# A change to a kernel

A Trainium2 kernel in raw Bass. Each change is traced through the code before it is run; then its result is given, and at the end why.

## The inputs

From the reference program:

~~~python
kernel_name = 'mk_flamingo_gated_d1_seqx_r8_66e871'
~~~

The reference program's inputs, by name, type and shape:

~~~text
x: float32 [8, 256, 128]
ctx_1024: float32 [8, 64, 128]
g_xattn: float32 [1]
g_ffn: float32 [1]
L0_xattn_Wq: float32 [128, 128]
L0_xattn_bq: float32 [128]
L0_xattn_Wk: float32 [128, 128]
L0_xattn_bk: float32 [128]
L0_xattn_Wv: float32 [128, 128]
L0_xattn_bv: float32 [128]
L0_xattn_Wo: float32 [128, 128]
L0_xattn_bo: float32 [128]
L0_ffn_w_router: float32 [128, 8]
L0_ffn_w1: float32 [8, 128, 512]
L0_ffn_b1: float32 [8, 512]
L0_ffn_w2: float32 [8, 512, 128]
L0_ffn_b2: float32 [8, 128]
~~~

## The kernel

This version passes the check below. Parts that the changes do not touch are left out, as marked.

~~~python
import concourse.bass as bass
import numpy as np
from concourse import mybir
from contextlib import ExitStack
F32 = mybir.dt.float32
BF16 = mybir.dt.bfloat16
I32 = mybir.dt.int32
U32 = mybir.dt.uint32
ALU = mybir.AluOpType
ACT = mybir.ActivationFunctionType
AX = mybir.AxisListType
P = 128
B, S, D = 8, 256, 128
N = 64
HEADS = 16
HD = D // HEADS
TOPK = 32
E_N = 8
F = 512
FC = F // P
TILES = B * S // P
PAIRS = HEADS // 2
VW = 2 * HD + 2
SCALE = float(HD) ** -0.5
NEG = -3.0e38
DROP = -float(2 ** 100)
HN = N // 2
HALF = TOPK // 2
DROPPED = P * HEADS * (N - TOPK)
EPS = 1e-5
CHUNKS = 2
CT = TILES // CHUNKS
UNITS = CT + E_N - 1
RING = 4
WW = 2 * F + FC + D
C_ID, C_HM, C_IOTA = 0, 128, 144
C_EDGE = C_IOTA + E_N
C_UPTO = C_EDGE + CT
C_UNIT = C_UPTO + E_N * E_N
C_BEFORE = C_UNIT + UNITS
C_W = C_BEFORE + P
LOOPS = ((4, 8), (10, 14))
FIRST_UNITS = 10
def build(nc, t):
    ctx = ExitStack()
    with ctx:
        def sb(name, shape, dt=F32):
            return ctx.enter_context(nc.sbuf_tensor(name, shape, dt))
        def ps(name, shape):
            return ctx.enter_context(nc.psum_tensor(name, shape, F32))
        def sem(name):
            return ctx.enter_context(nc.semaphore(name))
# ... lines 53 to 83 left out
        q_t = sb("q_t", [P, 2, P])
        s_sb = sb("s_sb", [P, 2, HEADS, N])
        hi = sb("hi", [P, HEADS, HN])
        pairs = sb("pairs", [P, 2 * HEADS, HN])
        rest = sb("rest", [P, 2 * HEADS, HN])
        ranks = sb("ranks", [P, 2 * HEADS, HALF])
        cross = sb("cross", [P, HEADS, HALF])
        limit = sb("limit", [P, HEADS])
        row_max = sb("row_max", [P, 2, HEADS])
        z_sb = sb("z_sb", [P, 2, PAIRS, P])
        drop = sb("drop", [P, 2, HEADS, N], BF16)
        drop_copy = sb("drop_copy", [P, HEADS * N], BF16)
        count = sb("count", [P, 1])
        count_all = sb("count_all", [1, 1], I32)
        work = sb("work", [P, HEADS, N])
        work8 = sb("work8", [P, HEADS, 8])
        drop_id = sb("drop_id", [P, P], BF16)
        p_t = sb("p_t", [P, PAIRS, P])
        rden = sb("rden", [P, HEADS])
        cn = sb("cn", [P, D])
        c_t = sb("c_t", [P, P])
        x1_all = sb("x1_all", [P, TILES, D])
        stats2 = sb("stats2", [P, 6])
        mv2 = sb("mv2", [P, 2])
        rstd2 = sb("rstd2", [P, 3])
        xn2 = sb("xn2", [P, 2, D])
        xn2_all = sb("xn2_all", [P, TILES, D])
        xn2_t = sb("xn2_t", [P, P])
        top8 = sb("top8", [P, 8])
# ... lines 113 to 117 left out
        share = sb("share", [P, 1])
        share_all = sb("share_all", [P, TILES])
        chosen = sb("chosen", [P, TILES, E_N], BF16)
        before = sb("before", [P, P], BF16)
        ones_bf = sb("ones_bf", [P, P], BF16)
# ... lines 123 to 130 left out
        slot = sb("slot", [P, CHUNKS, CT], U32)
# ... lines 132 to 155 left out
        ps_l = ps_att[:, 400:408]
        ps_count = ps_att[0:1, 408:409]
        x_first, x_rest = sem("x_first"), sem("x_rest")
        w_q, w_kv, w_late, w_moe, consts_in = sem("w_q"), sem("w_kv"), sem("w_late"), sem("w_moe"), sem("consts_in")
        consts_set, gate_ready = sem("consts_set"), sem("gate_ready")
        k_mm, k_ready, kb_zero, kb_ready = sem("k_mm"), sem("k_ready"), sem("kb_zero"), sem("kb_ready")
        v_mm, vb_zero, v_ready = sem("v_mm"), sem("vb_zero"), sem("v_ready")
        st1_raw, st1, var1, rsq1, r1 = sem("st1_raw"), sem("st1"), sem("var1"), sem("rsq1"), sem("r1")
        xn_ready, xt_mm, xt_ready, q_mm, q_ready = sem("xn_ready"), sem("xt_mm"), sem("xt_ready"), sem("q_mm"), sem("q_ready")
        s_mm, s_ready = sem("s_mm"), sem("s_ready")
        paired, max_ready, negated = sem("paired"), sem("max_ready"), sem("negated")
        found, removed = sem("found"), sem("removed")
        crossed, limit_ready, drop_ready, z_ready = sem("crossed"), sem("limit_ready"), sem("drop_ready"), sem("z_ready")
        count_ready, count_mm, count_read, drop_ok = sem("count_ready"), sem("count_mm"), sem("count_read"), sem("drop_ok")
        drop_id_set, p_mm, pt_ready = sem("drop_id_set"), sem("p_mm"), sem("pt_ready")
        pv_mm, rden_ready, cn_ready, c_mm, ct_ready, o_mm = sem("pv_mm"), sem("rden_ready"), sem("cn_ready"), sem("c_mm"), sem("ct_ready"), sem("o_mm")
        x1_ready = sem("x1_ready")
        st2_raw, st2, var2, rsq2, r2 = sem("st2_raw"), sem("st2"), sem("var2"), sem("rsq2"), sem("r2")
        xn2_kept = sem("xn2_kept")
        xn2_ready, x2_mm, x2_ready, l_mm = sem("xn2_ready"), sem("x2_mm"), sem("x2_ready"), sem("l_mm")
        top_ready, dl_ready, el_ready, idx_ready = sem("top_ready"), sem("dl_ready"), sem("el_ready"), sem("idx_ready")
        share_a, idxf_ready, share_ready, chosen_ready = sem("share_a"), sem("idxf_ready"), sem("share_ready"), sem("chosen_ready")
        rank_mm, plan = sem("rank_mm"), sem("plan")
        slot_ready, expert_ready, scattered, cleared = sem("slot_ready"), sem("expert_ready"), sem("scattered"), sem("cleared")
        zeros_set, before_set = sem("zeros_set"), sem("before_set")
        w_in = [sem(f"w_in{i}") for i in range(RING)]
        xs_in = [sem(f"xs_in{i}") for i in range(RING)]
        xs_mm, xs_ready, h_mm, h_ready, y_mm, y_ready = (sem("xs_mm"), sem("xs_ready"), sem("h_mm"), sem("h_ready"),
                                                        sem("y_mm"), sem("y_ready"))
        y_out, y_in, out_ready, stored = sem("y_out"), sem("y_in"), sem("out_ready"), sem("stored")
        block = ctx.enter_context(nc.Block())
        class Unit:
            def __init__(self, chunk, j, slot, turn):
                self.chunk, self.j, self.slot = chunk, j, slot
                self.n = j + chunk * UNITS
                self.uses = turn + 1 + chunk * len(range(slot, UNITS, RING))
        def run(step_of, first, last):
            def go(eng):
                def peeled(k):
                    j = 2 * (k - FIRST_UNITS)
                    js = range(j, UNITS if k == TILES else j + 2) if FIRST_UNITS <= k <= TILES else ()
                    step_of(k, k % 2, k, k // 2, [Unit(0, j, j % RING, j // RING) for j in js])
                k = first
                for a, b in LOOPS:
                    for k in range(k, min(a, last)):
                        peeled(k)
                    with eng.Fori(a // 2, b // 2) as i:
                        for par in range(2):
                            slots = range(2 * par, 2 * par + 2) if a >= FIRST_UNITS else ()
                            step_of(i * 2 + par, par, None, i,
                                    [Unit(0, i * 4 - 2 * FIRST_UNITS + u, u, i - FIRST_UNITS // 2) for u in slots])
                    k = b
                for k in range(k, last):
                    peeled(k)
            return go
        def second_chunk(eng, unit_of, last=UNITS):
            turns = last // RING
            with eng.Fori(0, turns) as i:
                for u in range(RING):
                    unit_of(Unit(1, i * RING + u, u, i))
            for j in range(turns * RING, last):
                unit_of(Unit(1, j, j % RING, j // RING))
        def has(k, lag):
            return k is None or 0 <= k - lag < TILES
        def later(k, lag, n):
            return k is None or k - lag >= n
        @block.sync
        def _(sp):
            sp.dma_start(x_all[:, 0:2, :], t["x"][:, 0:2, :]).then_inc(x_first, 16)
            sp.dma_start(const[:], t["const"]).then_inc(consts_in, 16)
            sp.dma_start(wq[:], t["wq"]).then_inc(w_q, 16)
            sp.dma_start(bq[:], t["bq"]).then_inc(w_q, 16)
            sp.dma_start(x_all[:, 2:TILES, :], t["x"][:, 2:TILES, :]).then_inc(x_rest, 16)
            sp.wait_ge(zeros_set, 1)
            for ch in range(CHUNKS):
                sp.dma_start(t["xs"][ch].rearrange("(j p) d -> p j d", p=P),
                             zeros[:].unsqueeze(1).to_broadcast([P, UNITS, D])).then_inc(cleared, 16)
            def load(u):
                e = sp.value_load(expert[0:1, u.chunk, bass.ds(u.j, 1)], min_val=0, max_val=E_N - 1)
                sp.dma_start(w_ring[:, u.slot, :], t["w"][bass.ds(e, 1), :, :].rearrange("a p n -> (a p) n")
                             ).then_inc(w_in[u.slot], 16)
                sp.dma_start(xs_ring[:, u.slot, :], t["xs"][u.chunk][bass.ds(u.j * P, P), :]).then_inc(xs_in[u.slot], 16)
            def store_then_load(u, more):
                sp.wait_ge(y_ready, u.n + 3)
                sp.dma_start(t["ys"][u.chunk][bass.ds(u.j * P, P), :],
                             y_all[:, bass.ds(u.j, 1), :].rearrange("p a d -> p (a d)")).then_inc(y_out, 16)
                if more:
                    load(Unit(u.chunk, u.j + RING, u.slot, 0))
            def first_loads(ch):
                sp.wait_ge(expert_ready, ch + 1)
                sp.wait_ge(scattered, 16 * CT * (ch + 1))
                for j in range(RING):
                    load(Unit(ch, j, j, 0))
            first_loads(0)
            with sp.Fori(LOOPS[1][0] // 2, LOOPS[1][1] // 2) as i:
                for u in range(RING):
                    store_then_load(Unit(0, i * RING - 2 * FIRST_UNITS + u, u, 0), True)
            for j in range(2 * (LOOPS[1][1] - FIRST_UNITS), UNITS):
                store_then_load(Unit(0, j, j % RING, 0), j + RING < UNITS)
            first_loads(1)
            turns = (UNITS - RING) // RING
            with sp.Fori(0, turns) as i:
                for u in range(RING):
                    store_then_load(Unit(1, i * RING + u, u, 0), True)
            for j in range(turns * RING, UNITS):
                store_then_load(Unit(1, j, j % RING, 0), j + RING < UNITS)
            for ch in range(CHUNKS):
                for tt in range(CT):
                    sp.wait_ge(out_ready, ch * CT + tt + 1)
                    sp.dma_start(t["out"][:, ch * CT + tt, :], o_sb[:, ch, tt, :]).then_inc(stored, 16)
            sp.wait_ge(stored, 16 * TILES)
        @block.gpsimd
        def _(pool):
# ... lines 269 to 280 left out
            def rsqrt(st_sem, var_sem, rsq_sem, r_sem, mv_, r_, n):
                pool.wait_ge(st_sem, n + 1)
                pool.nop(nofuse=True)
                nc.gpsimd.tensor_scalar(r_[:, 2:3], mv_[:, 1:2], EPS, None, ALU.add).then_inc(var_sem, 1)
                pool.wait_ge(var_sem, n + 1)
                nc.gpsimd.tensor_tensor(r_[:, 0:1], r_[:, 2:3], half_neg[:], ALU.pow).then_inc(rsq_sem, 1)
                pool.wait_ge(rsq_sem, n + 1)
                pool.nop(nofuse=True)
                nc.gpsimd.tensor_scalar(r_[:, 1:2], mv_[:, 0:1], r_[:, 0:1], -1.0, ALU.mult, ALU.mult).then_inc(r_sem, 1)
            def spread_keys(b):
                nc.gpsimd.tensor_tensor(kb[:, b, :, :], k_t[:, b, :].unsqueeze(1).to_broadcast([P, HEADS, N]),
                                        head_mask.unsqueeze(2).to_broadcast([P, HEADS, N]),
                                        ALU.mult).then_inc(kb_ready, 1)
            def scatter(ch):
                pool.wait_ge(cleared, 16 * CHUNKS)
                pool.wait_ge(slot_ready, ch + 1)
                pool.wait_ge(xn2_kept, CT * (ch + 1))
                for tt in range(CT):
                    nc.gpsimd.indirect_dma_start(
                        t["xs"][ch], bass.IndirectOffsetOnAxis(slot[:, ch, tt:tt + 1], 0),
                        xn2_all[:, ch * CT + tt, :], None).then_inc(scattered, 16)
            def gather(ch):
                pool.wait_ge(y_out, 16 * UNITS * (ch + 1))
                for tt in range(CT):
                    nc.gpsimd.indirect_dma_start(
                        y_back[:, ch, tt, :], None, t["ys"][ch],
                        bass.IndirectOffsetOnAxis(slot[:, ch, tt:tt + 1], 0)).then_inc(y_in, 16)
            def step(k, par, kk, half, units):
                if kk == -2:
                    pool.wait_ge(k_ready, 1)
                    spread_keys(0)
                if has(kk, 0):
                    pool.wait_ge(max_ready, k + 1)
                    if later(kk, 0, 2):
                        pool.wait_ge(p_mm, k - 1)
                    nc.gpsimd.tensor_tensor(z_sb[:, par].rearrange("p j (h n) -> p (j h) n", h=2), s_sb[:, par],
                                            row_max[:, par].unsqueeze(2).to_broadcast([P, HEADS, N]),
                                            ALU.subtract).then_inc(z_ready, 1)
                if has(kk, 2):
                    pool.wait_ge(xn2_ready, k - 1)
                    nc.gpsimd.tensor_copy(xn2_all[:, bass.ds(k - 2, 1), :].rearrange("p a d -> p (a d)"), xn2[:, par, :]
                                          ).then_inc(xn2_kept, 1)
                if has(kk, -2):
                    rsqrt(st1, var1, rsq1, r1, mv[:, par, :], rstd[:, par, :], k + 2)
                if kk == -2:
                    for b in range(1, B):
                        spread_keys(b)
                if has(kk, 1):
                    rsqrt(st2, var2, rsq2, r2, mv2[:], rstd2[:], k - 1)
                if kk == CT + 1:
                    scatter(0)
            run(step, -2, TILES + 2)(pool)
            gather(0)
            scatter(1)
            gather(1)
        @block.scalar
        def _(act):
            act.dma_start(wk[:], t["wk"]).then_inc(w_kv, 16)
            act.dma_start(ctx_t[:], t["ctx"]).then_inc(w_kv, 16)
            act.dma_start(bk[:], t["bk"]).then_inc(w_kv, 16)
            act.dma_start(wv[:], t["wv"]).then_inc(w_kv, 16)
            act.dma_start(bv_row[:], t["bv"]).then_inc(w_kv, 16)
            act.dma_start(gates[:], t["gates"]).then_inc(w_late, 16)
# ... lines 344 to 346 left out
            for free_two in (xs_ready, h_ready, y_ready):
                act.sem_inc(free_two, 2)
            def norm(xin, r_, out, r_sem, n, out_sem):
                act.wait_ge(r_sem, n + 1)
                nc.scalar.activation(out, xin, ACT.Identity, scale=r_[:, 0:1], bias=r_[:, 1:2]).then_inc(out_sem, 1)
            def unit_rows(u):
                act.wait_ge(xs_mm, u.n + 1)
                act.wait_ge(h_mm, u.n + 1)
                nc.scalar.activation(xs_t[:, u.slot % 2, :], ps_xs, ACT.Copy).then_inc(xs_ready, 1)
            def unit_hidden(u):
                act.wait_ge(h_mm, u.n + 3)
                act.wait_ge(y_mm, u.n + 1)
                for c in range(FC):
                    last = nc.scalar.activation(h_t[:, u.slot % 2, c, :], ps_h[u.slot % 2][:, c, :], ACT.Relu,
                                                bias=w_ring[:, u.slot, 2 * F + c:2 * F + c + 1])
                last.then_inc(h_ready, 1)
            def unit_out(u):
                act.wait_ge(y_mm, u.n + 3)
                nc.scalar.activation(y_all[:, bass.ds(u.j, 1), :].rearrange("p a d -> p (a d)"), ps_y[u.slot % 2], ACT.Copy
                                     ).then_inc(y_ready, 1)
            def step(k, par, kk, half, units):
                nxt = (par + 1) % 2
                sel, att, rou = has(kk, 0), has(kk, 1), has(kk, 2)
                u = units + [None] * (3 - len(units))
                if att:
                    act.wait_ge(drop_ready, k)
                    if later(kk, 1, 1):
                        act.wait_ge(count_mm, k - 1)
                    nc.scalar.activation(drop_copy[:], drop[:, nxt].rearrange("p h n -> p (h n)"), ACT.Copy,
                                         accum_out=count[:]).then_inc(count_ready, 1)
                if rou:
                    if later(kk, 2, 1):
                        act.wait_ge(xn2_kept, k - 2)
                    norm(x1_all[:, bass.ds(k - 2, 1), :], rstd2, xn2[:, par, :], r2, k - 2, xn2_ready)
                if sel:
                    act.wait_ge(paired, 2 * k + 1)
                    if later(kk, 0, 1):
                        act.wait_ge(found, 4 * k)
                    nc.scalar.activation(pairs[:, HEADS:2 * HEADS, :], hi[:], ACT.Copy, scale=-1.0).then_inc(negated, 1)
                if rou:
                    act.wait_ge(x2_mm, k - 1)
                    nc.scalar.activation(xn2_t[:], ps_x2, ACT.Copy).then_inc(x2_ready, 1)
                if u[0]:
                    unit_rows(u[0])
                    unit_hidden(u[0])
                if rou:
                    act.wait_ge(dl_ready, k - 1)
                    nc.scalar.activation(el[:], dl[:], ACT.Exp, accum_out=esum[:]).then_inc(el_ready, 1)
                if att:
                    act.wait_ge(p_mm, k)
                    if later(kk, 1, 1):
                        act.wait_ge(pv_mm, k - 1)
                    nc.scalar.activation(p_t[:], ps_p, ACT.Exp, scale=SCALE).then_inc(pt_ready, 1)
                if u[1]:
                    unit_rows(u[1])
                if has(kk, -1):
                    act.wait_ge(s_mm, k + 2)
                    if later(kk, -1, 2):
                        act.wait_ge(z_ready, k)
                        act.wait_ge(drop_ok, k)
                    nc.scalar.activation(s_sb[:, nxt], ps_s[:], ACT.Copy).then_inc(s_ready, 1)
                if att:
                    act.wait_ge(c_mm, k)
                    if later(kk, 1, 1):
                        act.wait_ge(o_mm, k - 1)
                    nc.scalar.activation(c_t[:], ps_c, ACT.Copy).then_inc(ct_ready, 1)
                if u[1]:
                    unit_hidden(u[1])
# ... lines 415 to 421 left out
                if u[2]:
                    unit_out(u[2])
                if has(kk, -2):
                    norm(x_all[:, bass.ds(k + 2, 1), :], rstd[:, par, :], xn[:, par, :], r1, k + 2, xn_ready)
                    act.wait_ge(xt_mm, k + 3)
                    nc.scalar.activation(xn_t[:, par, :], ps_xt, ACT.Copy).then_inc(xt_ready, 1)
                    if kk == -2:
                        act.wait_ge(w_q, 32)
                    act.wait_ge(q_mm, k + 3)
                    nc.scalar.activation(q_t[:, par, :], ps_q, ACT.Identity, bias=bq[:]).then_inc(q_ready, 1)
                if kk == -2:
                    act.wait_ge(v_mm, 1)
                    act.wait_ge(vb_zero, 3)
                    for hh in range(2):
                        rows = slice(64 * hh, 64 * hh + 64)
                        src = ps_p[rows, :, :].rearrange("p b (j h d) -> p b j h d", h=2, d=HD)[:, :, :, hh, :]
                        nc.scalar.activation(vb[rows, :, :, hh * HD:hh * HD + HD], src, ACT.Copy).then_inc(v_ready, 1)
                    act.wait_ge(w_late, 64)
                    nc.scalar.activation(tg[:], gates[:], ACT.Tanh).then_inc(gate_ready, 1)
            act.wait_ge(w_kv, 80)
            act.wait_ge(k_mm, 1)
            nc.scalar.activation(k_t[:], ps_s[:, 0:8, :], ACT.Identity, bias=bk[:]).then_inc(k_ready, 1)
            run(step, -2, TILES + 2)(act)
            act.wait_ge(y_out, 16 * UNITS)
            def unit(u):
                unit_rows(u)
                unit_hidden(u)
                unit_out(u)
            second_chunk(act, unit)
        @block.vector
        def _(dve):
            def find(k, r, side):
                src = rest if r else pairs
                for g in range(side * HEADS, side * HEADS + HEADS):
                    last = nc.vector.max(ranks[:, g, 8 * r:8 * r + 8], src[:, g, :])
                last.then_inc(found, 1)
            def remove(k, side):
                dve.wait_ge(found, 4 * k + 1 + side)
                dve.nop(nofuse=True)
                for g in range(side * HEADS, side * HEADS + HEADS):
                    last = nc.vector.match_replace(rest[:, g, :], ranks[:, g, 0:8], pairs[:, g, :], NEG)
                last.then_inc(removed, 1)
            def drop_exactly(par):
                dve.drain()
                nc.vector.tensor_copy(work[:], s_sb[:, par])
                with dve.Fori(0, TOPK // 8):
                    dve.drain()
                    for h in range(HEADS):
                        nc.vector.max(work8[:, h, :], work[:, h, :])
                    dve.drain()
                    for h in range(HEADS):
                        nc.vector.match_replace(work[:, h, :], work8[:, h, :], work[:, h, :], NEG)
                dve.drain()
                nc.vector.tensor_scalar(drop[:, par], work[:], NEG, None, ALU.is_gt)
                dve.drain()
            def check_ties(k, par, kk):
                if not has(kk, 1):
                    return
                nxt = (par + 1) % 2
                dve.wait_ge(count_mm, k)
                nc.vector.tensor_copy(count_all[:], ps_count).then_inc(count_read, 1)
                dve.wait_ge(count_read, k)
                dve.nop(nofuse=True)
                dve.reg_load(left_out, count_all[:])
                with dve.If_ne(left_out, DROPPED):
                    drop_exactly(nxt)
                dve.drain().then_inc(drop_ok, 1)
            def dispatch(ch):
                p0 = 10 * ch + 1
                dve.wait_ge(rank_mm, ch + 1)
                nc.vector.tensor_tensor(full[:], ps_total.unsqueeze(2).to_broadcast([P, E_N, CT]),
                                        edges.unsqueeze(1).to_broadcast([P, E_N, CT]), ALU.is_gt).then_inc(plan, 1)
                dve.wait_ge(plan, p0)
                nc.vector.tensor_reduce(n_units[:], full[:], AX.X, ALU.add).then_inc(plan, 1)
                dve.wait_ge(plan, p0 + 1)
                nc.vector.tensor_tensor(upto[:], n_units[:].unsqueeze(1).to_broadcast([P, E_N, E_N]),
                                        upto_mask.rearrange("p (a b) -> p a b", b=E_N), ALU.mult).then_inc(plan, 1)
                dve.wait_ge(plan, p0 + 2)
                nc.vector.tensor_reduce(last_unit[:], upto[:], AX.X, ALU.add).then_inc(plan, 1)
                dve.wait_ge(plan, p0 + 3)
                nc.vector.tensor_tensor(first_unit[:], last_unit[:], n_units[:], ALU.subtract).then_inc(plan, 1)
                dve.wait_ge(plan, p0 + 4)
                nc.vector.scalar_tensor_tensor(place[:], first_unit[:].unsqueeze(1).to_broadcast([P, CT, E_N]), float(P),
                                               ps_rank, ALU.mult, ALU.add).then_inc(plan, 1)
                dve.wait_ge(plan, p0 + 5)
                nc.vector.tensor_tensor(place_own[:], place[:], chosen[:, ch * CT:ch * CT + CT, :], ALU.mult).then_inc(plan, 1)
                dve.wait_ge(plan, p0 + 6)
                nc.vector.tensor_reduce(slot_f[:], place_own[:], AX.X, ALU.add).then_inc(plan, 1)
                nc.vector.tensor_tensor(past[:], last_unit[0:1, :].unsqueeze(1).to_broadcast([1, UNITS, E_N]),
                                        unit_no[0:1, :].unsqueeze(2).to_broadcast([1, UNITS, E_N]), ALU.is_le).then_inc(plan, 1)
                dve.wait_ge(plan, p0 + 7)
                nc.vector.tensor_copy(slot[:, ch, :], slot_f[:]).then_inc(slot_ready, 1)
                dve.wait_ge(plan, p0 + 8)
                nc.vector.tensor_reduce(expert_f[:], past[:], AX.X, ALU.add).then_inc(plan, 1)
                dve.wait_ge(plan, p0 + 9)
                nc.vector.tensor_scalar(expert[:, ch, :], expert_f[:], float(E_N - 1), None, ALU.min).then_inc(expert_ready, 1)
            def combine(ch):
                for tt in range(CT):
                    tile = ch * CT + tt
                    if tt == 0:
                        dve.wait_ge(y_in, 16 * CT * (ch + 1))
                    nc.vector.scalar_tensor_tensor(o_sb[:, ch, tt, :], y_back[:, ch, tt, :], share_all[:, tile:tile + 1],
                                                   x1_all[:, tile, :], ALU.mult, ALU.add).then_inc(out_ready, 1)
            def step(k, par, kk, half, units):
                nxt = (par + 1) % 2
                sel, att, rou, fr = has(kk, 0), has(kk, 1), has(kk, 2), has(kk, -2)
                if sel:
                    dve.wait_ge(s_ready, k + 1)
                    if later(kk, 0, 1):
                        dve.wait_ge(negated, k)
                    nc.vector.tensor_tensor(hi[:], s_sb[:, par, :, 0:HN], s_sb[:, par, :, HN:N], ALU.max).then_inc(paired, 1)
                    nc.vector.tensor_tensor(pairs[:, 0:HEADS, :], s_sb[:, par, :, 0:HN], s_sb[:, par, :, HN:N], ALU.min
                                            ).then_inc(paired, 1)
                    dve.wait_ge(paired, 2 * k + 1)
                    if later(kk, 0, 2):
                        dve.wait_ge(z_ready, k - 1)
                    nc.vector.tensor_reduce(row_max[:, par], hi[:], AX.X, ALU.max).then_inc(max_ready, 1)
# ... lines 539 to 594 left out
                if sel:
# ... lines 596 to 601 left out
                    dve.wait_ge(crossed, k + 1)
                    nc.vector.tensor_reduce(limit[:], cross[:], AX.X, ALU.max).then_inc(limit_ready, 1)
                if att:
                    dve.wait_ge(o_mm, k)
                    if kk == 1:
                        dve.wait_ge(gate_ready, 1)
                    x1 = x1_all[:, bass.ds(k - 1, 1), :].rearrange("p a d -> p (a d)")
                    nc.vector.scalar_tensor_tensor(x1, ps_o, tg[:, 0:1],
                                                   x_all[:, bass.ds(k - 1, 1), :].rearrange("p a d -> p (a d)"),
                                                   ALU.mult, ALU.add).then_inc(x1_ready, 1)
                if sel:
                    dve.wait_ge(limit_ready, k + 1)
                    if later(kk, 0, 2):
                        dve.wait_ge(p_mm, k - 1)
                    nc.vector.tensor_tensor(drop[:, par], s_sb[:, par], limit[:].unsqueeze(2).to_broadcast([P, HEADS, N]),
                                            ALU.is_le).then_inc(drop_ready, 1)
                if att:
                    dve.wait_ge(x1_ready, k)
                    dve.nop(nofuse=True)
                    nc.vector.bn_stats(stats2[:], x1).then_inc(st2_raw, 1)
                    dve.wait_ge(st2_raw, k)
                    if later(kk, 1, 1):
                        dve.wait_ge(r2, k - 1)
                    dve.nop(nofuse=True)
                    nc.vector.bn_aggr(mv2[:], stats2[:]).then_inc(st2, 1)
# ... lines 627 to 629 left out
            nc.vector.tensor_copy(before[:], const[:, C_BEFORE:C_BEFORE + P]).then_inc(before_set, 1)
            run(step, -2, TILES + 2)(dve)
            dve.wait_ge(chosen_ready, TILES)
            dispatch(1)
            dve.wait_ge(share_ready, TILES)
            combine(0)
            combine(1)
        @block.tensor
        def _(pe):
            def unit_rows(u, fronts):
                pe.wait_ge(xs_in[u.slot], u.uses * 16)
                pe.wait_ge(xs_ready, u.n + 2)
                pe.wait_ge(q_ready, fronts)
                nc.tensor.transpose(ps_xs, xs_ring[:, u.slot, :], ident).then_inc(xs_mm, 1)
            def unit_hidden(u):
                pe.wait_ge(w_in[u.slot], u.uses * 16)
                pe.wait_ge(h_ready, u.n + 1)
                pe.wait_ge(xs_ready, u.n + 3)
                for c in range(FC):
                    last = nc.tensor.matmul(ps_h[u.slot % 2][:, c, :], w_ring[:, u.slot, c * P:c * P + P],
                                            xs_t[:, u.slot % 2, :], start=True, stop=True)
                last.then_inc(h_mm, 1)
            def unit_out(u):
                pe.wait_ge(y_ready, u.n + 1)
                pe.wait_ge(h_ready, u.n + 3)
                y = ps_y[u.slot % 2]
                for c in range(FC):
                    nc.tensor.matmul(y, h_t[:, u.slot % 2, c, :], w_ring[:, u.slot, F + c * D:F + c * D + D],
                                     start=(c == 0), stop=False)
                nc.tensor.matmul(y, ones_row[:], w_ring[0:1, u.slot, 2 * F + FC:WW], start=False, stop=True).then_inc(y_mm, 1)
            def rank(ch):
                pe.wait_ge(chosen_ready, CT * (ch + 1))
                pe.wait_ge(before_set, 1)
                own = chosen[:, ch * CT:ch * CT + CT, :]
                nc.tensor.matmul(ps_rank, before[:], own, start=True, stop=False)
                for tt in range(CT - 1):
                    left = CT - 1 - tt
                    nc.tensor.matmul(ps_rank[:, tt + 1:CT, :], ones_bf[:],
                                     own[:, tt:tt + 1, :].to_broadcast([P, left, E_N]), start=False, stop=(left == 1))
                for tt in range(CT):
                    last = nc.tensor.matmul(ps_total, ones_bf[:], own[:, tt, :], start=(tt == 0), stop=(tt == CT - 1))
                last.then_inc(rank_mm, 1)
            def step(k, par, kk, half, units):
                nxt = (par + 1) % 2
                att = has(kk, 1)
                att_batch, next_batch = (half - 1 + par, half + par) if kk is None else ((kk - 1) // 2, (kk + 1) // 2)
                fronts = k + 2 if kk is None else min(kk + 2, TILES)
                u = units + [None] * (3 - len(units))
                if has(kk, 2):
                    pe.wait_ge(xn2_ready, k - 1)
                    nc.tensor.transpose(ps_x2, xn2[:, par, :], ident).then_inc(x2_mm, 1)
                    pe.wait_ge(x2_ready, k - 1)
                    nc.tensor.matmul(ps_l, xn2_t[:], wr[:], start=True, stop=True).then_inc(l_mm, 1)
                if att:
                    pe.wait_ge(count_ready, k)
                    nc.tensor.matmul(ps_count, count[:], ones_col[:], start=True, stop=True).then_inc(count_mm, 1)
                if u[0]:
                    if kk == FIRST_UNITS:
                        pe.wait_ge(expert_ready, 1)
                    unit_rows(u[0], fronts)
                    unit_hidden(u[0])
                if att:
                    pe.wait_ge(drop_ok, k)
                    pe.wait_ge(z_ready, k)
                    if kk == 1:
                        pe.wait_ge(drop_id_set, 1)
                    pe.wait_ge(s_ready, (k + 1) if kk is None or kk < TILES else TILES)
                    for j in range(PAIRS):
                        nc.tensor.matmul(ps_p[:, j, :], z_sb[:, nxt, j, :], ident, start=True, stop=False, is_transpose=True)
                        last = nc.tensor.matmul(ps_p[:, j, :], drop[:, nxt, 2 * j:2 * j + 2, :].rearrange("p h n -> p (h n)"),
                                                drop_id[:], start=False, stop=True)
                    last.then_inc(p_mm, 1)
                if u[1]:
                    unit_rows(u[1], fronts)
                if att:
                    pe.wait_ge(pt_ready, k)
                    if later(kk, 1, 1):
                        pe.wait_ge(idx_ready, k - 1)
                    for j in range(PAIRS):
                        last = nc.tensor.matmul(ps_pv[:, j, :], p_t[:, j, :],
                                                vb[:, bass.ds(att_batch, 1), j, :].rearrange("p a v -> p (a v)"),
                                                start=True, stop=True)
                    last.then_inc(pv_mm, 1)
                if kk == CT + 1:
                    rank(0)
                if has(kk, -1):
# ... lines 716 to 721 left out
                    for hh in range(2):
                        last = nc.tensor.matmul(ps_s[:, 8 * hh:8 * hh + 8, :], q_t[:, nxt, :],
                                                kb[:, bass.ds(next_batch, 1), 8 * hh:8 * hh + 8, :].rearrange("p a h n -> p (a h n)"),
                                                start=True, stop=True)
                    last.then_inc(s_mm, 1)
                if att:
                    pe.wait_ge(cn_ready, k)
# ... lines 729 to 744 left out
                if has(kk, -2):
                    pe.wait_ge(xn_ready, k + 3)
                    if later(kk, -2, 1):
                        pe.wait_ge(q_ready, k + 2)
                    if units:
# ... lines 750 to 754 left out
                    nc.tensor.matmul(ps_q, wq[:], xn_t[:, par, :], start=True, stop=True).then_inc(q_mm, 1)
            pe.sem_inc(h_mm, 2)
            pe.sem_inc(y_mm, 2)
            pe.wait_ge(w_kv, 80)
            nc.tensor.matmul(ps_s[:, 0:8, :], wk[:], ctx_t[:, :, 0, :], start=True, stop=True).then_inc(k_mm, 1)
            pe.wait_ge(consts_set, 4)
            pe.wait_ge(k_ready, 1)
            for b in range(B):
                nc.tensor.matmul(ps_p[:, b, :], ctx_t[:, b, :, :].rearrange("p a n -> p (a n)"), wv[:], start=True, stop=False)
                last = nc.tensor.matmul(ps_p[:, b, :], ones_row[:], bv_row[:], start=False, stop=True)
            last.then_inc(v_mm, 1)
            pe.wait_ge(consts_in, 16)
            run(step, -2, TILES + 2)(pe)
            rank(1)
            pe.wait_ge(expert_ready, 2)
            def unit(u):
                unit_rows(u, TILES)
                unit_hidden(u)
                unit_out(u)
            second_chunk(pe, unit)
def kernel(**inputs):
    import concourse.bacc as bacc
    from concourse.bass_utils import run_bass_kernel_spmd
    a = {n: np.asarray(v) for n, v in inputs.items()}
    L = "L0_xattn_"
    M = "L0_ffn_"
    const = np.zeros((P, C_W), np.float32)
    const[:, C_ID:C_ID + P] = np.eye(P, dtype=np.float32)
    const[np.arange(P), C_HM + np.arange(P) // HD] = 1.0
    const[:, C_IOTA:C_IOTA + E_N] = np.arange(E_N, dtype=np.float32)
    const[:, C_EDGE:C_EDGE + CT] = P * np.arange(CT)
    const[:, C_UPTO:C_UPTO + E_N * E_N] = np.tril(np.ones((E_N, E_N))).ravel()
    const[:, C_UNIT:C_UNIT + UNITS] = np.arange(UNITS)
    const[:, C_BEFORE:C_BEFORE + P] = np.triu(np.ones((P, P)), 1)
    c = a["ctx_1024"].transpose(2, 0, 1)
    arrays = {
        "x": a["x"].reshape(TILES, P, D).transpose(1, 0, 2),
        "const": const,
        "wq": a[L + "Wq"].T, "wk": a[L + "Wk"].T, "wv": a[L + "Wv"].T, "wo": a[L + "Wo"].T,
        "bq": a[L + "bq"].reshape(P, 1), "bk": a[L + "bk"].reshape(P, 1),
        "bv": a[L + "bv"].reshape(1, D), "bo": a[L + "bo"].reshape(1, D),
        "ctx": np.stack([c, c], axis=2),
        "gates": np.broadcast_to(np.concatenate([a["g_xattn"], a["g_ffn"]])[None, :], (P, 2)),
        "wr": a[M + "w_router"],
        "w": np.concatenate([
            a[M + "w1"],
            a[M + "w2"].reshape(E_N, FC, P, D).transpose(0, 2, 1, 3).reshape(E_N, P, F),
            a[M + "b1"].reshape(E_N, FC, P).transpose(0, 2, 1),
            np.broadcast_to(a[M + "b2"][:, None, :], (E_N, P, D)),
        ], axis=2),
    }
    nc = bacc.Bacc("TRN2", target_bir_lowering=False, num_devices=1)
    t, feed = {}, {}
    for n, v in arrays.items():
        v = np.ascontiguousarray(v)
        feed["in_" + n] = v
        t[n] = nc.dram_tensor("in_" + n, v.shape, F32, kind="ExternalInput").ap()
    out = nc.dram_tensor("out", (TILES, P, D), F32, kind="ExternalOutput").ap()
    t["out"] = out.rearrange("t p d -> p t d")
    for n in ("xs", "ys"):
        t[n] = [nc.dram_tensor(f"{n}{ch}", (UNITS * P, D), F32, kind="Internal").ap() for ch in range(CHUNKS)]
    build(nc, t)
    r = run_bass_kernel_spmd(nc, [feed], core_ids=[0])
    return r.results[0]["out"].reshape(B, S, D)
~~~

## The check

Each version is built for the chip and then run in the instruction-level simulator with its race detector on. The run must end, and the outputs must be finite and agree with the reference within bounds. A version can fail by a data race, a semaphore race, a deadlock, NaN or inf, wrong values, a read of memory that it has not written, or a refusal by the build. The simulator fills memory that was never written with NaN and refuses most reads of bytes that still belong to an earlier tile.

## Change 1, to the kernel above

~~~diff
--- before.py
+++ after.py
@@ -92,7 +92,6 @@
         row_max = sb("row_max", [P, 2, HEADS])
         z_sb = sb("z_sb", [P, 2, PAIRS, P])
         drop = sb("drop", [P, 2, HEADS, N], BF16)
-        drop_copy = sb("drop_copy", [P, HEADS * N], BF16)
         count = sb("count", [P, 1])
         count_all = sb("count_all", [1, 1], I32)
         work = sb("work", [P, HEADS, N])
@@ -166,7 +165,7 @@
         paired, max_ready, negated = sem("paired"), sem("max_ready"), sem("negated")
         found, removed = sem("found"), sem("removed")
         crossed, limit_ready, drop_ready, z_ready = sem("crossed"), sem("limit_ready"), sem("drop_ready"), sem("z_ready")
-        count_ready, count_mm, count_read, drop_ok = sem("count_ready"), sem("count_mm"), sem("count_read"), sem("drop_ok")
+        count_mm, count_read, drop_ok = sem("count_mm"), sem("count_read"), sem("drop_ok")
         drop_id_set, p_mm, pt_ready = sem("drop_id_set"), sem("p_mm"), sem("pt_ready")
         pv_mm, rden_ready, cn_ready, c_mm, ct_ready, o_mm = sem("pv_mm"), sem("rden_ready"), sem("cn_ready"), sem("c_mm"), sem("ct_ready"), sem("o_mm")
         x1_ready = sem("x1_ready")
@@ -208,13 +207,26 @@
                 for k in range(k, last):
                     peeled(k)
             return go
-        def second_chunk(eng, unit_of, last=UNITS):
-            turns = last // RING
+        def second_chunk(eng, rows, hidden, out):
+            def unit(j):
+                return Unit(1, j, j % RING, j // RING)
+            rows(unit(0))
+            rows(unit(1))
+            hidden(unit(0))
+            turns = (UNITS - 2) // RING
             with eng.Fori(0, turns) as i:
-                for u in range(RING):
-                    unit_of(Unit(1, i * RING + u, u, i))
-            for j in range(turns * RING, last):
-                unit_of(Unit(1, j, j % RING, j // RING))
+                def in_turn(j):
+                    return Unit(1, i * RING + j, j % RING, i + j // RING)
+                for j in range(RING):
+                    rows(in_turn(j + 2))
+                    hidden(in_turn(j + 1))
+                    out(in_turn(j))
+            for j in range(turns * RING, UNITS):
+                if j + 2 < UNITS:
+                    rows(unit(j + 2))
+                if j + 1 < UNITS:
+                    hidden(unit(j + 1))
+                out(unit(j))
         def has(k, lag):
             return k is None or 0 <= k - lag < TILES
         def later(k, lag, n):
@@ -330,8 +342,8 @@
                 if kk == CT + 1:
                     scatter(0)
             run(step, -2, TILES + 2)(pool)
+            scatter(1)
             gather(0)
-            scatter(1)
             gather(1)
         @block.scalar
         def _(act):
@@ -368,12 +380,6 @@
                 nxt = (par + 1) % 2
                 sel, att, rou = has(kk, 0), has(kk, 1), has(kk, 2)
                 u = units + [None] * (3 - len(units))
-                if att:
-                    act.wait_ge(drop_ready, k)
-                    if later(kk, 1, 1):
-                        act.wait_ge(count_mm, k - 1)
-                    nc.scalar.activation(drop_copy[:], drop[:, nxt].rearrange("p h n -> p (h n)"), ACT.Copy,
-                                         accum_out=count[:]).then_inc(count_ready, 1)
                 if rou:
                     if later(kk, 2, 1):
                         act.wait_ge(xn2_kept, k - 2)
@@ -386,6 +392,11 @@
                 if rou:
                     act.wait_ge(x2_mm, k - 1)
                     nc.scalar.activation(xn2_t[:], ps_x2, ACT.Copy).then_inc(x2_ready, 1)
+                if att:
+                    act.wait_ge(count_mm, k)
+                    if later(kk, 1, 1):
+                        act.wait_ge(drop_ok, k - 1)
+                    nc.scalar.activation(count_all[:], ps_count, ACT.Copy).then_inc(count_read, 1)
                 if u[0]:
                     unit_rows(u[0])
                     unit_hidden(u[0])
@@ -443,11 +454,7 @@
             nc.scalar.activation(k_t[:], ps_s[:, 0:8, :], ACT.Identity, bias=bk[:]).then_inc(k_ready, 1)
             run(step, -2, TILES + 2)(act)
             act.wait_ge(y_out, 16 * UNITS)
-            def unit(u):
-                unit_rows(u)
-                unit_hidden(u)
-                unit_out(u)
-            second_chunk(act, unit)
+            second_chunk(act, unit_rows, unit_hidden, unit_out)
         @block.vector
         def _(dve):
             def find(k, r, side):
@@ -478,14 +485,12 @@
                 if not has(kk, 1):
                     return
                 nxt = (par + 1) % 2
-                dve.wait_ge(count_mm, k)
-                nc.vector.tensor_copy(count_all[:], ps_count).then_inc(count_read, 1)
                 dve.wait_ge(count_read, k)
                 dve.nop(nofuse=True)
                 dve.reg_load(left_out, count_all[:])
                 with dve.If_ne(left_out, DROPPED):
                     drop_exactly(nxt)
-                dve.drain().then_inc(drop_ok, 1)
+                dve.sem_inc(drop_ok, 1)
             def dispatch(ch):
                 p0 = 10 * ch + 1
                 dve.wait_ge(rank_mm, ch + 1)
@@ -613,8 +618,11 @@
                     dve.wait_ge(limit_ready, k + 1)
                     if later(kk, 0, 2):
                         dve.wait_ge(p_mm, k - 1)
-                    nc.vector.tensor_tensor(drop[:, par], s_sb[:, par], limit[:].unsqueeze(2).to_broadcast([P, HEADS, N]),
-                                            ALU.is_le).then_inc(drop_ready, 1)
+                    if later(kk, 0, 1):
+                        dve.wait_ge(count_mm, k)
+                    nc.vector.scalar_tensor_tensor(drop[:, par], s_sb[:, par], 0.0,
+                                                   limit[:].unsqueeze(2).to_broadcast([P, HEADS, N]),
+                                                   ALU.add, ALU.is_le, accum_out=count[:]).then_inc(drop_ready, 1)
                 if att:
                     dve.wait_ge(x1_ready, k)
                     dve.nop(nofuse=True)
@@ -681,7 +689,7 @@
                     pe.wait_ge(x2_ready, k - 1)
                     nc.tensor.matmul(ps_l, xn2_t[:], wr[:], start=True, stop=True).then_inc(l_mm, 1)
                 if att:
-                    pe.wait_ge(count_ready, k)
+                    pe.wait_ge(drop_ready, k)
                     nc.tensor.matmul(ps_count, count[:], ones_col[:], start=True, stop=True).then_inc(count_mm, 1)
                 if u[0]:
                     if kk == FIRST_UNITS:
@@ -767,11 +775,7 @@
             run(step, -2, TILES + 2)(pe)
             rank(1)
             pe.wait_ge(expert_ready, 2)
-            def unit(u):
-                unit_rows(u, TILES)
-                unit_hidden(u)
-                unit_out(u)
-            second_chunk(pe, unit)
+            second_chunk(pe, lambda u: unit_rows(u, TILES), unit_hidden, unit_out)
 def kernel(**inputs):
     import concourse.bacc as bacc
     from concourse.bass_utils import run_bass_kernel_spmd
~~~

### Trace

**Step 1, the diff by hunk.**
- `drop_copy` [P,1024] BF16 is deleted, along with semaphore `count_ready`.
- `second_chunk` becomes a skewed pipeline over rows, hidden and out. It touches `xs_ring`, `w_ring`, `xs_t`, `h_t`, `ps_xs`, `ps_h`, `ps_y`.
- Pool: `scatter(1)` moves before `gather(0)`.
- ScalarE: the copy and accumulate into `count` goes. A copy `ps_count` -> `count_all` is added, with waits `count_mm` k and `drop_ok` k-1 and an increment of `count_read`.
- VectorE: `check_ties` loses its copy. `drop_ok` is now raised by `sem_inc`, no longer by a drain. The `drop` instruction becomes `scalar_tensor_tensor` with `accum_out=count[:]` and a wait `count_mm` k.
- TensorE: the count matmul waits on `drop_ready` k.
- ScalarE and TensorE call the new `second_chunk`.

**Step 2, the new count.** `drop` = ((s + 0.0) is_le limit), which is the old predicate. The sum per partition is 16*32 = 512 without ties, in fp32. The ones matmul gives 128*512 = 65536 = `DROPPED`. Inputs and output are in SBUF and two tensor streams are used, which VectorE has. The Trainium skill's VectorE page on held instructions describes an accumulator output as a second instruction, the accumulator read. `drop_ready` is attached to the whole operation, so `count` is written before TensorE's `pe.wait_ge(drop_ready, k)` passes. `drop_exactly` leaves `count` alone, as before.

**Step 3, reuse of `count`.** VectorE writes tile 0 at k=0 with no wait, and nobody has read it. At k=1 it waits `count_mm` >= 1, the matmul of tile 0. At k=9 it waits 9, at k=15 it waits 15. TensorE issues that matmul in the same step k, needing `drop_ready` k from step k-1 and the router work of k-2. Neither needs the `drop` write of step k, so there is no cycle.

**Step 4, `count_all`.** ScalarE can read PSUM and write SBUF. 65536 is exact in fp32 and goes to an I32 cell, one element at partition 0. First trip k=1: wait `count_mm` 1, write, `count_read` 1. VectorE waits `count_read` 1, then `reg_load`, branch, `drop_ok` 1. At k=2 ScalarE waits `drop_ok` 1 before overwriting. At k=16 it waits `drop_ok` 15. The load has delivered its register before the branch can be decided, so the `sem_inc` after it covers the read.

**Step 5, can that order deadlock?** Before the new copy, ScalarE waits `paired` 2k+1 (start of VectorE's step k), `found` 4k (the previous step) and `x2_mm` k-1 (TensorE, from ScalarE's own `xn2_ready`). TensorE before the count matmul waits `x2_ready` k-1, issued by ScalarE just before. At k=16 and 17 the `sel` parts vanish on all engines alike. The call of `check_ties` lies in the left-out part of `step`, but the printed `sel` block with the `paired` increment opens the step. On the printed lines nothing closes a cycle.

**Step 6, the lost drain.** Does anyone rely on `drop_ok` meaning that VectorE is idle? TensorE reads `drop[:, nxt]` after `drop_ok` k, but the ordinary write is covered by its own `drop_ready` k wait at the count matmul. ScalarE overwrites `s_sb[:, nxt]` (tile k+1 over tile k-1) after `drop_ok` k. The read by the `drop` instruction is covered through `count_mm` k, which TensorE raises after `drop_ready` k. In the tie path, `drop_exactly` itself ends with `dve.drain()`. The PSUM page warns that a sequencer increment is no completion signal for engine work in flight. Here the drain stands before it, and without ties no write of that block exists.

**Step 7, the lost `drop_ready` wait on ScalarE.** It stood before the writes to `xn2`, `pairs` and `xn2_t`. `xn2` has `xn2_kept` k-2 and, for TensorE's read, the previous `x2_mm` that ScalarE waited on. `pairs` has `found` 4k, whose last rounds follow `remove`. `xn2_t` is read by the `ps_l` matmul of the previous step. TensorE issues the next transpose after that matmul, matmuls complete in program order, and `x2_mm` k-1 therefore covers it.

**Step 8, bank of `ps_count`.** `ps_l` and `ps_count` share bank `ps_att`. Could ScalarE read column 408 while VectorE reads 400:408? The PSUM page of the Trainium skill counts two reads by different engines as a collision. TensorE writes `ps_count` right after `l_mm`. If VectorE read `ps_l` only after `check_ties`, the `count_read` wait orders the pair; if it read earlier, the same bank already met TensorE's count write. The router lines are left out, so the order is not shown and this remains a risk. TensorE's later `ps_pv` write follows `drop_ok` k and hence `count_read` k.

**Step 9, `second_chunk` indices.** `UNITS` is 15, `turns` = 13//4 = 3. Prologue: rows 0, 1, hidden 0. i=0: rows 2..5, hidden 1..4, out 0..3. i=2: rows 10..13, hidden 9..12, out 8..11. Tail: rows 14, hidden 13, out 12; hidden 14, out 13; out 14. Each occurs once. Unit 13: slot 1, turn 2+5//4 = 3, uses 4 + 4, correct for four earlier uses of slot 1.

**Step 10, its semaphores.** `xs_ready`, `h_ready`, `y_ready`, `h_mm`, `y_mm` start at 2. For TensorE, rows(n+2) needs ScalarE rows(n+1); hidden(n+1) needs rows(n+1) and hidden(n-1); out(n) needs hidden(n) and out(n-2). ScalarE issued all of these before its matching turn. ScalarE rows(n+2) needs TensorE hidden(n), an earlier turn; hidden(n+1) needs TensorE hidden(n+1) and out(n-1). `xs_t`, `h_t` and the PSUM pairs keep two halves. SP holds four units loaded and refills after out(n), beyond the lookahead of two. No cycle.

**Step 11, banks there.** TensorE out(n) may now overlap ScalarE out(n-1), in the other `ps_y` half. Whether the halves lie in separate banks is in the left-out allocations. `ps_h` halves are 2 KiB each. The rest of the overlap depends on the same unseen lines.

**Step 12, Pool order.** `scatter(1)` needs `slot_ready` 2 and `xn2_kept` 16, neither depending on a gather. Could chunk 1 stores now satisfy `gather(0)`'s wait of 240? Such a store needs chunk 1's `y_ready`, and ScalarE starts that chunk only after `act.wait_ge(y_out, 16 * UNITS)`, so all chunk 0 stores have landed. Both chunks have their own `xs` and `ys`. `gather(1)` waits 480 yet not `y_in`, so `combine(0)`'s 128 is separated from it by no wait. Moving `scatter(1)` adds no wait and removes none there, and `gather(1)` still follows the whole second chunk of compute.

**Step 13, weighing.** No certain fault emerges. The riskiest new access is ScalarE's write of `count_all`, closed by `act.wait_ge(drop_ok, k - 1)`. The remaining doubts are bank sharing of the `ps_y` halves and of `ps_l` beside `ps_count`, both in unseen lines. A pass is expected, with a PSUM bank conflict as the second guess.

Verdict before the run: it passes the check (chance of passing: 75 in 100).

### Result

The version failed with a semaphore race.

~~~text
SemaphoreRace: Pool (I-1110) increments semaphore 191:y_in from 128 to 144 and is not ordered after DVE (I-4649)'s wait for it >= 128, which can be met by Pool (I-1085) (incremented it to 16), Pool (I-1088) (incremented it to 32), Pool (I-1091) (incremented it to 48), Pool (I-1094) (incremented it to 64), Pool (I-1097) (incremented it to 80), Pool (I-1100) (incremented it to 96), Pool (I-1103) (incremented it to 112), Pool (I-1106) (incremented it to 128) and also by Pool (I-1088) (incremented it to 32), Pool (I-1091) (incremented it to 48), Pool (I-1094) (incremented it to 64), Pool (I-1097) (incremented it to 80), Pool (I-1100) (incremented it to 96), Pool (I-1103) (incremented it to 112), Pool (I-1106) (incremented it to 128) and this update: on hardware the wait may pass after either.
~~~

## Trying a fix

Pool's I-1110 is the first DMA of `gather(1)`, taking `y_in` from 128 to 144. DVE's I-4649 is the wait of `combine(0)` for 128, which the eight DMAs of `gather(0)` should meet; the message's second list replaces the first with I-1110. Step 12 saw the missing wait but judged the move harmless. Before it, `scatter(1)` followed `gather(0)` on the Pool queue, and `gather(1)` reached 480 in `y_out` only through chunk 1 loads that wait for `scattered` 256; that chain likely ordered the increments. With `scatter(1)` first, 480 implies nothing about `gather(0)` finishing. Pool needs `y_in` at 128 before `gather(1)`, which keeps the early scatter. `scattered` needs no such cure: `slot_ready` 2 follows `rank(1)`, behind chunk 0 units loaded after SP's wait for 128.

~~~diff
--- before.py
+++ after.py
@@ -345,4 +345,5 @@
             scatter(1)
             gather(0)
+            pool.wait_ge(y_in, 16 * CT)
             gather(1)
         @block.scalar
~~~

Pool issues `gather(1)` only after all eight increments of `gather(0)`, so 144 is ordered after everything that DVE's wait for 128 counts. No deadlock follows: `gather(0)` needs only chunk 0 stores, and `scatter(1)` is already issued. The count 16 * 8 = 128 is exact. What remains is a fault hidden so far, such as a PSUM bank shared in the skewed `second_chunk` or beside `ps_count`; the allocations are unseen. A pass is likely. Chance of passing: 85 in 100.

The patched version passed the check.

The run confirms that the added wait removes the reported race and that no other fault shows in the check; the patched version was not run on a chip. The patch is a cure: every increment of the second gather now follows those counted by VectorE's wait. It gives up any overlap of the two gathers on Pool, and keeps the early scatter. `pool.wait_ge(out_ready, 1)` would also order it, untested.

## Why change 1 failed

The rule comes from the Trainium skill's DMA page: two DMAs in flight on one semaphore can satisfy a wait before the earlier data has landed. Before the change, a finished `scatter(1)` likely meant a finished `gather(0)`, since each engine's increment lands after that engine's earlier writes. After it, a chip could read stale `y_back` in `combine(0)`, since no wait excludes it (not run).

The trace in hindsight. Step 12 reached the right pair and then dismissed it with "Moving `scatter(1)` adds no wait and removes none there". No wait line was removed, but the meaning of `y_out` 480 changed. The question to ask was what that wait proves about `gather(0)` in the old order and in the new one.

The closing remark that `gather(1)` follows the whole second chunk argued from elapsed time, not from an order. Step 13's "No certain fault emerges" inherits this.

The bank doubts of steps 8 and 11 concern lines that the repair leaves alone, and the patched version passed, so the checker met no fault there. The index counts of step 9 and the semaphore offsets of step 10 recount correctly.

To carry over. When a change reorders DMA batches on a queue and two of them increment one cumulative semaphore, trace what the later batch's own waits prove about completion of the earlier one. If neither that completion nor the consumer's wait is implied, the later increments can fill the earlier count.
